# A change to a kernel

A Trainium2 kernel in raw Bass. Each change is traced through the code before it is run; then its result is given, and at the end why.

## The inputs

From the reference program:

~~~python
kernel_name = 'mk_adaln_d1_jaxref_r4_33bfbf'
_drawn_inputs = setup_inputs
def setup_inputs(seed: int=0):
    np.random.seed(seed)
    _w = jnp.asarray
    def _L0_attn_setup():
        import jax, jax.numpy as jnp
        import numpy as np
        EPS = 1.1920929e-07
        def _rms(x):
            return x * jax.lax.rsqrt(jnp.mean(x * x, axis=-1, keepdims=True) + EPS)
        key = jax.random.key(seed)
        k0, k1, k2, k3 = jax.random.split(key, 4)
        B, S, D, DFF = (4, 512, 512, 2048)
        x = jax.random.normal(k0, (B, S, D), dtype=jnp.float32)
        w_qkv = jax.random.normal(k1, (3 * D, D), dtype=jnp.float32) * 0.02
        w_swiglu = jax.random.normal(k2, (2 * DFF, D), dtype=jnp.float32) * 0.02
        w_out = jax.random.normal(k3, (D, DFF), dtype=jnp.float32) * 0.02
        return {'x': x, 'w_qkv': w_qkv, 'w_swiglu': w_swiglu, 'w_out': w_out}
    _L0_attn_in = _L0_attn_setup()
    def _L0_ffn_setup():
        import jax, jax.numpy as jnp
        import numpy as np
        K = 2
        def gelu(v):
            return jax.nn.gelu(v, approximate=False)
        key = jax.random.key(seed)
        ks = jax.random.split(key, 10)
        B, S, D, H, E = (4, 512, 512, 256, 8)
        SH = 2 * H
        u = lambda k_, shape, b: jax.random.uniform(k_, shape, jnp.float32, -b, b)
        return {'x': jax.random.normal(ks[0], (B, S, D), jnp.float32), 'gate_w': u(ks[1], (D, E), 1.0 / D), 'w1': u(ks[2], (E, D, H), 1.0 / D), 'b1': u(ks[3], (E, H), 1.0 / np.sqrt(D)), 'w2': u(ks[4], (E, H, D), 1.0 / H), 'b2': u(ks[5], (E, D), 1.0 / np.sqrt(H)), 'shared_w1': u(ks[6], (D, SH), 1.0 / D), 'shared_b1': u(ks[7], (SH,), 1.0 / np.sqrt(D)), 'shared_w2': u(ks[8], (SH, D), 1.0 / SH), 'shared_b2': u(ks[9], (D,), 1.0 / np.sqrt(SH))}
    _L0_ffn_in = _L0_ffn_setup()
    _L0_c = _w((lambda *s: np.random.randn(*s).astype(np.float32) * 0.05)(2, 512))
    _L0_wmod = _w((lambda *s: np.random.randn(*s).astype(np.float32) * 0.05)(512, 6 * 512) * 512 ** (-0.5))
    _d = {'L0_attn_x': _L0_attn_in['x'], 'L0_attn_w_qkv': _L0_attn_in['w_qkv'], 'L0_attn_w_swiglu': _L0_attn_in['w_swiglu'], 'L0_attn_w_out': _L0_attn_in['w_out'], 'L0_ffn_gate_w': _L0_ffn_in['gate_w'], 'L0_ffn_w1': _L0_ffn_in['w1'], 'L0_ffn_b1': _L0_ffn_in['b1'], 'L0_ffn_w2': _L0_ffn_in['w2'], 'L0_ffn_b2': _L0_ffn_in['b2'], 'L0_ffn_shared_w1': _L0_ffn_in['shared_w1'], 'L0_ffn_shared_b1': _L0_ffn_in['shared_b1'], 'L0_ffn_shared_w2': _L0_ffn_in['shared_w2'], 'L0_ffn_shared_b2': _L0_ffn_in['shared_b2'], 'L0_c': _L0_c, 'L0_wmod': _L0_wmod}
    _x0 = _d['L0_attn_x']
    _d['L0_attn_x'] = jax.random.normal(jax.random.fold_in(jax.random.key(seed), 1), (2, 2048, 512), dtype=_x0.dtype)
    del _x0
    return _d
def setup_inputs(seed=0):
    import zlib
    import numpy as np
    out = dict(_drawn_inputs(seed))
    spreads = {}
    factors = {'L0_attn_w_qkv': 8.0,
     'L0_attn_w_swiglu': 8.0,
     'L0_attn_w_out': 8.0,
     'L0_ffn_gate_w': 170.887,
     'L0_ffn_w1': 200.0,
     'L0_ffn_b1': 200.0,
     'L0_ffn_w2': 187.852,
     'L0_ffn_b2': 200.0,
     'L0_ffn_shared_w1': 200.0,
     'L0_ffn_shared_b1': 200.0,
     'L0_ffn_shared_w2': 200.0,
     'L0_ffn_shared_b2': 200.0}
    for name, (base, spread) in spreads.items():
        noise = np.random.default_rng([zlib.crc32(name.encode()), seed]).standard_normal(out[name].shape)
        drawn = base * np.exp(spread * noise) if base else spread * noise
        out[name] = jnp.asarray(drawn.astype(out[name].dtype))
    for name, factor in factors.items():
        out[name] = (out[name] * factor).astype(out[name].dtype)
    return out
~~~

## The kernel

This version passes the check below. Parts that the changes do not touch are left out, as marked.

~~~python
from collections import namedtuple
from contextlib import ExitStack
import math
import concourse.bass as bass
from concourse import mybir
F32 = mybir.dt.float32
F32R = mybir.dt.float32r
I32 = mybir.dt.int32
U32 = mybir.dt.uint32
ALU = mybir.AluOpType
ACT = mybir.ActivationFunctionType
AX_X = mybir.AxisListType.X
P = 128
TT = 512
LN_EPS = 1e-05
W_EPS = 1e-06
# ... lines 17 to 22 left out
KB = 1024
BASE = 16512
SIZE = 212832
V_SA, V_CA, V_GA, V_SB, V_CB, V_GB = range(6)
MOD_ORDER = (V_CA, V_SA, V_GA, V_SB, V_CB, V_GB)
def build(nc, x_tok, c, wmod, w_qkv, w_swi, w_sh, w_exp, b1s, b1r, b2p, b2s, gate_w, ident, tri, rank, tokid, ebase,
          thr, jota, steps, dues, jcol_in, list0, zrows, out):
    N, D = x_tok.shape
    NT = N // TT
    NC = D // P
    NB_SEQ = c.shape[1] // NC
    T_SEQ = NT // NB_SEQ
    E = gate_w.shape[1] // NC
    NSUB = TT // P
    NG = N // P
    G_SEQ = NG // NB_SEQ
# ... lines 39 to 46 left out
    MOE_W = w_sh.shape[2]
    NSLOT = (2 * N + E * (P - 1)) // P
# ... lines 49 to 56 left out
    E_PLACE = (32, 48, 64, 80, 0, 16, 96, 112)
# ... lines 58 to 65 left out
    mod_dram = nc.dram_tensor("mod_rows", (6, NB_SEQ, D), F32, kind="Internal").ap()
    ctx = ExitStack()
    with ctx:
        def at(name, kb, shape, dt=F32):
            return nc.alloc_sbuf_tensor_at(name, shape, dt, offset=BASE + int(kb * KB))
        def sem(name):
            return ctx.enter_context(nc.semaphore(name))
        def sems(suffix, names):
            return namedtuple("Sems", names)(*[sem(f"{n}_{suffix}") for n in names.split()])
# ... lines 75 to 77 left out
        e_t, W_t, kv_sum, den_t = [[at(f"{n}{i}", 4 * k + 2 * i, [P, D]) for i in range(2)]
# ... lines 79 to 81 left out
        w_t, kv_t = [[at(f"{n}{i}", 24 + 4 * k + 2 * i, [P, D]) for i in range(2)] for k, n in enumerate(("w_t", "kv_t"))]
# ... lines 83 to 99 left out
        xr = at("xr", 164, [P, 2 * NSUB, D])
        xc_hi = at("xc_hi", 180, [P, 2, D], F32R)
        xc_lo = at("xc_lo", 184, [P, 2, D], F32R)
        gain_a = [at(f"gain_a{q}", 188 + 4 * q, [P, D]) for q in range(NB_SEQ)]
        shift_a = [at(f"shift_a{q}", 190 + 4 * q, [P, D]) for q in range(NB_SEQ)]
        junk = [at(f"junk{i}", 200 + 2 * i, [P, D]) for i in range(2)]
# ... lines 106 to 112 left out
        ga_t = [at(f"ga_t{q}", 192 + 2 * q, [P, D]) for q in range(NB_SEQ)]
# ... lines 114 to 153 left out
        tri_t = sm("tri_t", [P, P])
        ident_t = sm("ident_t", [P, P])
        tab_at = small[0]
        tab = nc.alloc_sbuf_tensor_at("tab", [P, 2, NSLOT], I32, offset=BASE + tab_at)
        c_t = sm("c_t", [P, NC * NB_SEQ])
        c_e = sm("c_e", [P, NC * NB_SEQ])
# ... lines 160 to 165 stand in the diff
        r2_a = sm("r2_a", [P, 2, NSUB])
        ms_a = sm("ms_a", [P, 2, 2])
        sd_a = sm("sd_a", [P, 2, 2])
        rk_a = sm("rk_a", [P, 2, 2])
        u_a = sm("u_a", [P, 2])
        a_a = sm("a_a", [P, 2])
# ... lines 172 to 201 left out
        bank = [ctx.enter_context(nc.psum_tensor(f"bank{i}", [P, TT], F32)) for i in range(8)]
        b_qk, b_x = bank[6], bank[7]
# ... lines 204 to 210 left out
        set_ok = sem("set_ok")
        c_exp, c_silu = sem("c_exp"), sem("c_silu")
        mod_mm, mod_row, gain_ok, shift_ok = [sem(n) for n in ("mod_mm", "mod_row", "gain_ok", "shift_ok")]
        mod_st = sem("mod_st")
        x0_in, xa_in, x_in, r_in = sem("x0_in"), sem("xa_in"), sem("x_in"), sem("r_in")
        r_st, x1_st, out_st = sem("r_st"), sem("x1_st"), sem("out_st")
# ... lines 217 to 223 stand in the diff
        n2 = sems("norm_2", "h_ok x1_ok tr_ok hT_ok logit_mm rows_ok lt_mm d_ok th_ok mask_ok rk_mm pos_ok gt_ok gt_tr gr_ok "
                         "cnt_mm tab_ok")
        lst_st = sem("lst_st")
        b_in, tb_in, gs_in = sem("b_in"), sem("tb_in"), sem("gs_in")
        b2_ok, g_st = sem("b2_ok"), sem("g_st")
# ... lines 229 to 236 left out
        rt = sems("routed", "tr_ok xh_ok xl_ok up u1_ok u_ok gl_ok gt_ok gh_ok gl_lo dn og_ok gr_ok o_ok")
        PASS = {"b": 0, "c": 1, "s": 2}
# ... lines 239 to 244 left out
        def piece_of(i):
# ... lines 246 to 254 left out
            at_ = E_PLACE[e] * KB // 4 + part * 2 * MOE_W
            both = w_all[:, at_:at_ + 2 * MOE_W].rearrange("p (m k n) -> p m k n", k=2, n=n)
            return w_exp[e, part], both[:, :, 0, :], both[:, :, 1, :], MOE_W
        def part_of(h):
            k, two = h // 2, slice(h % 2 * 2, h % 2 * 2 + 2)
            cols = slice(k * D, (k + 1) * D)
            return raw_q[:, two, cols], w_blk[:, 1 + two.start:1 + two.stop, 0, cols], w_blk[:, 1 + two.start:1 + two.stop, 1, cols]
        SP_PIECES = 8
        def norm_bank(u):
            return b_x if u < LAST else bank[6]
        block = ctx.enter_context(nc.Block())
        @block.sync
        def _(sp):
# ... lines 268 to 276 left out
            def load_wmod(k):
                sp.dma_start(wmod_t[k % 3][:, :], wmod[MOD_ORDER[k]]).then_inc(wmod_in[k % 3], 16)
            def store_mod(k):
                sp.wait_ge(mod_row, k - 1)
                sp.dma_start(mod_dram[MOD_ORDER[k]], wmod_t[k % 3][0:NB_SEQ, 0:D]).then_inc(mod_st, 16)
            def store_y(g):
                sp.wait_ge(a.y_ok, g + 1)
# ... lines 284 to 289 left out
            load_wmod(0)
            load_wmod(1)
            sp.dma_start(xr[:, 0:1, :], rows_of(0)).then_inc(x0_in, 16)
            for dst, src in ((ident_t, ident), (tri_t, tri)):
                sp.dma_start(dst[:, :], src).then_inc(turn_in, 16)
            load_part(0)
            sp.dma_start(xr[:, 1:NSUB, :], rows_of(1, NSUB - 1)).then_inc(xa_in, 16)
            load_part(1)
            load_part(2)
# ... lines 299 to 318 stand in the diff
                    store_mod(g)
                if g == 3:
                    sp.wait_ge(mod_st, 16 * (2 * NB_SEQ + 2))
                    load_wmod(5)
                if g in (5, 6, 8, 10):
# ... lines 324 to 329 left out
                if g == NG - 4:
                    sp.wait_ge(mod_st, 16 * (2 * NB_SEQ + 4))
# ... lines 332 to 335 left out
            def load_bcast(dst, v, q):
                sp.dma_start(dst[:, :], mod_dram[v, q:q + 1, :].broadcast_to([P, D])).then_inc(bc_in, 16)
# ... lines 338 to 344 left out
            store_y(NG - 2)
            sp.wait_ge(a.tr_ok, NG)
            load_r(x_tok, 0)
            sp.wait_ge(a.rk_ok, NG)
            load_bcast(ga_t[0], V_GA, 0)
            load_bcast(ga_t[1], V_GA, 1)
            load_bcast(a1_t, V_CA, 0)
            load_bcast(b1_t, V_SA, 0)
            store_y(NG - 1)
            next_x("b", 1)
            for t in range(NT):
                nxt = ("b", t + 2) if t + 2 < NT else ("c", t + 2 - NT)
                next_x(*nxt)
                if t == T_SEQ - 1:
                    sp.wait_ge(r0_ok, NSUB * T_SEQ)
                    load_bcast(a1_t, V_CA, 1)
                    load_bcast(b1_t, V_SA, 1)
# ... lines 362 to 368 left out
            def second_norm_out(u):
                for g in range(NSUB):
                    sp.wait_ge(n2.h_ok, NSUB * u + g + 1)
# ... lines 372 to 380 left out
            def load_gain(q):
                sp.dma_start(gbs_t[q][:, :], mod_dram[V_GB, q:q + 1, :].broadcast_to([P, D])).then_inc(gs_in, 16)
# ... lines 383 to 452 left out
        def _(pool):
# ... lines 454 to 476 left out
            pool.wait_ge(a.mm, 3 * NG)
# ... lines 478 to 480 left out
            pool.wait_ge(y_st, 16 * NG)
# ... lines 482 to 520 left out
            def gather(j):
                if j >= NR:
                    pool.wait_ge(rt.tr_ok, j - NR + 1)
# ... lines 524 to 526 left out
            def scatter(j):
# ... lines 528 to 532 left out
                pool.indirect_dma_start(
                    out, bass.IndirectOffsetOnAxis(ap=ids_t[:, j:j + 1], axis=0), o_t[j % NO][:, :], None,
                    compute_op=ALU.add).then_inc(sc_st[j % NA], 16)
# ... lines 536 to 566 left out
        def _(pe):
# ... lines 568 to 581 left out
            def modulate(dst, k, lhs):
# ... lines 583 to 586 left out
                ins.then_inc(mod_mm, 1)
            bank_w, bank_e, bank_kv, bank_h = bank[0:4]
            def turn_group(g):
                pe.wait_ge(a.h_ok, g + 1)
                if g > 0:
                    pe.wait_ge(a.lo_ok, g)
                if 3 <= g < 7:
                    pe.wait_ge(mod_row, g - 2)
                for m in range(NC):
                    ins = nc.tensor.transpose(bank_h[:, m * P:(m + 1) * P], xr[:, g % (2 * NSUB), m * P:(m + 1) * P],
                                              ident_t[:, :])
                ins.then_inc(a.tr_ok, 1)
            def project(g, k):
                i = 3 * g + k
                if k == 0:
                    pe.wait_ge(a.lo_ok, g + 1)
                if i >= 4:
                    g4, k4 = (i - 4) // 3, (i - 4) % 3
                    if k4 == 2:
                        pe.wait_ge(a.kv_ok, g4 + 1)
                    else:
                        pe.wait_ge(a.we_ok, 2 * g4 + k4 + 1)
                for m in range(NC):
                    if g == 0 and m % 2 == 0:
                        pe.wait_ge(part_ok, 2 * k + m // 2 + 1)
                    tok = slice(m * P, (m + 1) * P)
                    ins = by_tokens(bank[4 + i % 4][:, :], xc_hi[:, g % 2, tok], xc_lo[:, g % 2, tok],
                                    w_blk[:, 1 + m, :, :], k * D, m == 0, m == NC - 1)
                ins.then_inc(a.mm, 1)
            def sums(g):
                pe.wait_ge(a.we_ok, 2 * g + 2)
                if g > 0:
                    pe.wait_ge(a.den_ok, g)
                for m in range(NC):
                    at_ = slice(m * P, (m + 1) * P)
                    ins = nc.tensor.transpose(bank_w[:, at_], w_t[g % 2][:, at_], ident_t[:, :])
                ins.then_inc(a.cum, 1)
                for m in range(NC):
                    at_ = slice(m * P, (m + 1) * P)
                    ins = nc.tensor.transpose(bank_e[:, at_], e_t[g % 2][:, at_], ident_t[:, :])
                ins.then_inc(a.cum, 1)
                pe.wait_ge(a.kv_ok, g + 1)
                if g > 0:
# ... lines 630 to 636 stand in the diff
            pe.wait_ge(c_silu, 2)
            modulate(bank[0][:, :], 0, same_rows(0))
            modulate(bank[1][:, :], 1, same_rows(0))
            pe.wait_ge(turn_in, 32)
            turn_group(0)
            for g in range(NG):
                project(g, 0)
                if g == 1:
                    pe.wait_ge(gain_ok, 1)
                    modulate(bank[0][:, :], 1, same_rows(1))
                if 0 < g and g + 1 < NG:
                    turn_group(g + 1)
                project(g, 1)
                if g == 0:
                    modulate(bank[2][:, :], 0, same_rows(1))
# ... lines 652 to 654 left out
                if g == 1:
                    pe.wait_ge(gain_ok, NB_SEQ)
                    pe.wait_ge(shift_ok, NB_SEQ)
# ... lines 658 to 660 left out
                if 1 <= g < 5:
                    pe.wait_ge(a.lo_ok, g + 2)
                    modulate(bank_h[0:NB_SEQ, :], g + 1, lambda m: c_t[:, m * NB_SEQ:(m + 1) * NB_SEQ])
            def up2(p, t, s):
# ... lines 665 to 668 left out
                first = NC * (NT * PASS[p] + t) if s == 0 else None
                for half in range(2):
# ... lines 671 to 674 left out
                    from_x(bank[4 + o % 3][:, :], w, half * QKV_W, first if half == 0 else None).then_inc(f.up, 1)
            def up1(t, s):
# ... lines 677 to 681 left out
                from_x(bank[4 + s % 2][:, :], w_shr[:, s, :, :], 0, NC * (NT * PASS["s"] + t) if s == 0 else None).then_inc(f.up, 1)
            def down(p, t, s, w, col, nb):
# ... lines 684 to 686 left out
                for g in range(NSUB):
                    if s == 0:
                        if t > 0:
                            pe.wait_ge(f.ev_ok, NSUB * (t - 1) + g + 1)
                        elif p != "b":
                            pe.wait_ge(ffn["b" if p == "c" else "c"].ev_ok, NSUB * LAST + g + 1)
                        elif g == 0:
                            pe.wait_ge(a.den_ok, NG)
                            pe.wait_ge(a.sum_ok, NG)
# ... lines 696 to 705 left out
            def rows_to_hT(u, g):
                pe.wait_ge(n2.h_ok, NSUB * u + g + 1)
# ... lines 708 to 711 left out
                ins.then_inc(n2.tr_ok, 1)
# ... lines 713 to 724 left out
            def ranks_of(u):
                pe.wait_ge(n2.mask_ok, u + 1)
                at_ = norm_bank(u)[:, 0:NSUB * E]
                nc.tensor.matmul(at_, tri_t[:, :], mask[:, :, :], start=True, stop=False)
                nc.tensor.matmul(at_, mean_w[:, :], prev[:, :, :], start=False, stop=True).then_inc(n2.rk_mm, 1)
# ... lines 730 to 734 left out
            pe.wait_ge(a.kv_ok, NG - 1)
            pe.wait_ge(a.we_ok, 2 * NG)
# ... lines 737 to 763 left out
            def slot_rows(j):
# ... lines 765 to 770 left out
                ins.then_inc(rt.tr_ok, 1)
# ... lines 772 to 869 left out
        def _(act):
            nc.scalar.preload_act_table_set(EXP_LN_SET)
            act.wait_ge(c_in, 16)
            nc.scalar.activation(c_e[:, :], c_t[:, :], ACT.Exp, scale=-1.0).then_inc(c_exp, 1)
            n_chain = [0]
            def then(ins):
                n_chain[0] += 1
                ins.then_inc(act_chain, 1)
                act.wait_ge(act_chain, n_chain[0])
            def split(ready, count):
                act.wait_ge(ready, count)
                for m in range(NC):
                    nc.scalar.activation(ch(x_hi, m), ch(x_t, m), ACT.Copy).then_inc(xh_ok, 1)
            def weights_hi(h):
                raw_, hi, _ = part_of(h)
                act.wait_ge(part_in[h // 2], 16)
                ins = nc.scalar.activation(hi, raw_, ACT.Copy).then_inc(part_hi, 1)
# ... lines 887 to 889 left out
            def take_shift(q):
                act.wait_ge(mod_mm, 2 * (q + 1))
                nc.scalar.activation(shift_a[q][:, :], bank[1 if q == 0 else 0][:, :], ACT.Copy).then_inc(shift_ok, 1)
            def columns_hi(g):
                act.wait_ge(a.tr_ok, g + 1)
                if g >= 2:
                    act.wait_ge(a.mm, 3 * (g - 1))
                nc.scalar.activation(xc_hi[:, g % 2, :], bank[3][:, :], ACT.Copy).then_inc(a.hi_ok, 1)
            def square_h(g):
                act.wait_ge(a.h_ok, g + 1)
                act.wait_ge(a.sq_ok, g)
                nc.scalar.activation(junk[0][:, :], xr[:, g % (2 * NSUB), :], ACT.Square,
                                     accum_out=ss_a[:, g // NSUB % 2, g % NSUB:g % NSUB + 1]).then_inc(a.sq_ok, 1)
            def seed_spread(t, first=0, end=NSUB):
                act.wait_ge(a.va_ok, t + 1 if (t, first) == (0, 0) else t + 2)
                then(nc.scalar.activation(sv_a[:, 0, first:end], va_a[:, t % 2, first:end], ACT.Ln))
                nc.scalar.activation(sv_a[:, 0, first:end], sv_a[:, 0, first:end], ACT.Exp, scale=-0.5).then_inc(a.sv_ok, 1)
            def seed_root(t):
                act.wait_ge(a.sq_ok, NSUB * (t + 1))
                act.wait_ge(a.r_ok, t)
                then(nc.scalar.activation(sv_a[:, 1, :], ss_a[:, t % 2, :], ACT.Ln, bias=eps_rms, scale=1.0 / D))
                nc.scalar.activation(sv_a[:, 1, :], sv_a[:, 1, :], ACT.Exp, scale=-0.5).then_inc(a.ss_ok, 1)
            def square(g, k):
                i = 3 * g + k
                act.wait_ge(a.mm, i + 1)
                act.wait_ge(a.ms_ok, 2 * g + k)
                nc.scalar.activation(junk[1][:, :], bank[4 + i % 4][:, :], ACT.Square,
                                     accum_out=ms_a[:, g % 2, k:k + 1]).then_inc(a.ms_ok, 1)
            def seed(g):
                act.wait_ge(a.ms_ok, 2 * g + 2)
                act.wait_ge(a.r_ok, g // NSUB + 1)
                then(nc.scalar.activation(sd_a[:, g % 2, :], ms_a[:, g % 2, :], ACT.Ln, bias=eps_rms,
                                          scale=r2_a[:, g // NSUB % 2, g % NSUB:g % NSUB + 1]))
                nc.scalar.activation(sd_a[:, g % 2, :], sd_a[:, g % 2, :], ACT.Exp, scale=-0.5).then_inc(a.seed_ok, 1)
            def exponential(g, k, dst):
                i = 3 * g + k
                act.wait_ge(a.rk_ok, g + 1)
                if g >= 2:
                    act.wait_ge(a.cum, 3 * (g - 2) + k + 1)
# ... lines 929 to 947 stand in the diff
                then(nc.scalar.activation(rec_t[:, :], den_t[g % 2][:, :], ACT.Ln, scale=SEED_SCALE))
                nc.scalar.activation(rec_t[:, :], rec_t[:, :], ACT.Exp, scale=-1.0,
                                     bias=seed_shift).then_inc(a.rec_ok, 1)
            def take_row(k):
                act.wait_ge(mod_mm, k + 3)
                nc.scalar.activation(wmod_t[k % 3][0:NB_SEQ, 0:D], bank[3][0:NB_SEQ, :], ACT.Copy).then_inc(mod_row, 1)
            seed_spread(0, 0, 1)
# ... lines 955 to 960 left out
            seed_spread(0, 1, NSUB)
            weights_hi(4)
            weights_hi(5)
            square_h(0)
            for g in range(NG):
                square(g, 0)
                if g + 1 < NG:
                    columns_hi(g + 1)
                if g == 0:
                    for n in range(1, NSUB):
                        square_h(n)
                    seed_root(0)
# ... lines 973 to 985 stand in the diff
                exponential(g, 1, e_t)
# ... lines 987 to 994 stand in the diff
                    split(x_in, 16)
            def block_bc(p, t, s):
                f = ffn[p]
                act.wait_ge(f.up, 2 * (NB * t + s) + 1)
                nc.scalar.activation(act_t[:, s % 2, :], bank[4 + 2 * s % 3][:, :], ACT.Silu).then_inc(f.act_ok, 1)
                act.wait_ge(f.s_ok, NB * t + s + 1)
                nc.scalar.activation(s_hi[:, s % 3, :], s_t[:, s % 2, :], ACT.Copy).then_inc(f.sh_ok, 1)
            def block_s(t, s):
# ... lines 1003 to 1006 left out
                nc.scalar.activation(s_t[:, s % 2, :], bank[4 + s % 2][:, :], ACT.Gelu,
                                     bias=b1s_t[:, s:s + 1]).then_inc(f.act_ok, 1)
# ... lines 1009 to 1011 left out
                nc.scalar.activation(s_hi[:, (NB_S * t + s) % 3, :], s_t[:, s % 2, :], ACT.Copy).then_inc(f.sh_ok, 1)
            def take_hT(u, g):
                act.wait_ge(n2.tr_ok, NSUB * u + g + 1)
# ... lines 1015 to 1017 left out
                nc.scalar.activation(rows(hT)[:, :, g * P:(g + 1) * P],
                                     norm_bank(u)[:, :].rearrange("p (m n) -> p m n", m=NC), ACT.Copy).then_inc(n2.hT_ok, 1)
            def take_logits(u):
                act.wait_ge(n2.logit_mm, u + 1)
                nc.scalar.activation(lg_rows[:, :], norm_bank(u)[0:E, :], ACT.Copy).then_inc(n2.rows_ok, 1)
            def take_gates(u):
# ... lines 1024 to 1026 left out
                nc.scalar.activation(gr_t[:, :], norm_bank(u)[0:GK, :], ACT.Copy).then_inc(n2.gr_ok, 1)
            def tanh(u):
                act.wait_ge(n2.d_ok, u + 1)
                nc.scalar.activation(th[:, :], m1[:, :], ACT.Tanh, scale=0.5).then_inc(n2.th_ok, 1)
            nc.scalar.preload_act_table_set(SILU_SET)
            for p in "bc":
                for t in range(NT):
                    for s in range(NB):
# ... lines 1035 to 1041 stand in the diff
                            if t >= 2 and s == 1:
                                tanh(t - 2)
                            if t >= 2 and s == 3:
                                take_gates(t - 2)
                            if 4 <= s < 8:
                                take_hT(t - 1, s - 4)
# ... lines 1048 to 1054 left out
            def take_gin(t):
# ... lines 1056 to 1060 left out
                nc.scalar.activation(gin[t % 2][:, :], graw[:, :], ACT.Copy).then_inc(gin_ok, 1)
# ... lines 1062 to 1085 left out
            bank_x, bank_g = bank[4:6], bank[0:2]
            def slot_x(j):
                act.wait_ge(rt.tr_ok, j + 1)
                if j >= 2:
                    act.wait_ge(rt.up, j - 1)
                nc.scalar.activation(xT_hi[:, j % 2, :], bank_x[j % 2][:, :], ACT.Copy).then_inc(rt.xh_ok, 1)
# ... lines 1092 to 1096 left out
            def slot_g(j):
# ... lines 1098 to 1100 left out
                nc.scalar.activation(gT_hi[:, j % 2, :], bank_g[j % 2][:, 0:H], ACT.Copy).then_inc(rt.gh_ok, 1)
            def slot_o(j):
# ... lines 1103 to 1105 left out
                nc.scalar.activation(p_t[j % 2][:, :], bank_o[j % 2][:, :], ACT.Copy,
                                     scale=gate_t[:, j:j + 1]).then_inc(rt.og_ok, 1)
            bank_o = bank[2:4]
# ... lines 1109 to 1123 left out
        def _(dve):
            nc.vector.memset(eps_ln, LN_EPS)
            nc.vector.memset(eps_rms, RMS_EPS)
            nc.vector.memset(seed_shift, math.log(SEED_SCALE))
            nc.vector.memset(mean_w[:, :], 1.0).then_inc(set_ok, 1)
            n_chain = [0]
            def then(ins):
                n_chain[0] += 1
                ins.then_inc(dve_chain, 1)
                dve.wait_ge(dve_chain, n_chain[0])
            dve.wait_ge(c_exp, 1)
            then(nc.vector.tensor_scalar(c_e[:, :], c_e[:, :], 1.0, None, ALU.add))
# ... lines 1136 to 1138 left out
            nc.vector.tensor_copy(c_b[:, :, :], c_t[:, :].rearrange("p (k o) -> p k o", o=1).broadcast_to(
                [P, NC * NB_SEQ, P])).then_inc(c_silu, 1)
# ... lines 1141 to 1152 left out
            def take_gain(q):
                dve.wait_ge(mod_mm, 1 + 2 * q)
                nc.vector.tensor_scalar(gain_a[q][:, :], bank[2 * q][:, :], 1.0, None, ALU.add).then_inc(gain_ok, 1)
            def statistics(g):
                if g == 0:
                    dve.wait_ge(x0_in, 16)
                else:
# ... lines 1160 to 1168 stand in the diff
                step = sqv[:, 0:dst.shape[1]]
                then(nc.vector.tensor_tensor(step, seed_, seed_, ALU.mult))
                then(nc.vector.scalar_tensor_tensor(out=step, in0=step, scalar=-0.5, in1=of, op0=ALU.mult, op1=ALU.mult))
                then(nc.vector.scalar_tensor_tensor(out=dst, in0=step, scalar=1.5, in1=seed_, op0=ALU.add, op1=ALU.mult))
            def spread(t, first=0, end=NSUB):
                dve.wait_ge(a.sv_ok, t + 1 if (t, first) == (0, 0) else t + 2)
                dve.wait_ge(a.va_ok, t + 1 if (t, first) == (0, 0) else t + 2)
                one_step(rs_a[:, t % 2, first:end], sv_a[:, 0, first:end], va_a[:, t % 2, first:end])
            def norm(g):
                t, n = g // NSUB, g % NSUB
                q = t // T_SEQ
                row = xr[:, g % (2 * NSUB), :]
                dve.wait_ge(gain_ok, q + 1)
                then(nc.vector.scalar_tensor_tensor(out=row, in0=row, scalar=mv_a[:, t % 2, n, 0:1], in1=gain_a[q][:, :],
                                                    op0=ALU.subtract, op1=ALU.mult))
                if g > 0:
                    dve.wait_ge(shift_ok, q + 1)
                    shift(g)
            def shift(g):
                t, n = g // NSUB, g % NSUB
                row = xr[:, g % (2 * NSUB), :]
                by = shift_a[t // T_SEQ] if g > 0 else bank[1]
                nc.vector.scalar_tensor_tensor(out=row, in0=row, scalar=rs_a[:, t % 2, n:n + 1], in1=by[:, :],
                                               op0=ALU.mult, op1=ALU.add).then_inc(a.h_ok, 1)
            def roots(t):
                dve.wait_ge(a.sq_ok, NSUB * (t + 1))
                pair = r_pair[:, t % 2, :, :]
                then(nc.vector.tensor_scalar(var_t[:, :], ss_a[:, t % 2, :], 1.0 / D, RMS_EPS, ALU.mult, ALU.add))
                dve.wait_ge(a.ss_ok, t + 1)
                one_step(rstd[:, :], sv_a[:, 1, :], var_t[:, :])
                nc.vector.tensor_copy(pair[:, :, 0], rstd[:, :])
                then(nc.vector.tensor_scalar(pair[:, :, 1], rstd[:, :], -1.0, None, ALU.mult))
                nc.vector.scalar_tensor_tensor(out=r2_a[:, t % 2, :], in0=rstd[:, :], scalar=1.0 / D, in1=rstd[:, :],
                                               op0=ALU.mult, op1=ALU.mult).then_inc(a.r_ok, 1)
            def columns_lo(g):
                dve.wait_ge(a.hi_ok, g + 1)
                nc.vector.tensor_tensor(xc_lo[:, g % 2, :], bank[3][:, :], xc_hi[:, g % 2, :].bitcast(F32),
                                        ALU.subtract).then_inc(a.lo_ok, 1)
            def scales(g):
                t, n = g // NSUB, g % NSUB
                dve.wait_ge(a.r_ok, t + 1)
                dve.wait_ge(a.ms_ok, 2 * g + 2)
                then(nc.vector.tensor_scalar(u_a[:, :], ms_a[:, g % 2, :], r2_a[:, t % 2, n:n + 1], RMS_EPS, ALU.mult,
                                             ALU.add))
                dve.wait_ge(a.seed_ok, g + 1)
# ... lines 1214 to 1218 left out
                nc.vector.scalar_tensor_tensor(out=rk_a[:, g % 2, :], in0=b_a[:, :], scalar=1.5, in1=y0_a[:, :],
                                               op0=ALU.add, op1=ALU.mult).then_inc(a.rk_ok, 1)
            def k_times_v(g):
                t, n = g // NSUB, g % NSUB
                dve.wait_ge(a.mm, 3 * g + 3)
                dve.wait_ge(a.we_ok, 2 * g + 1)
                if g >= 2:
                    dve.wait_ge(a.cum, 3 * (g - 1))
                nc.vector.scalar_tensor_tensor(out=kv_t[g % 2][:, :], in0=bank[4 + (3 * g + 2) % 4][:, :],
                                               scalar=r_pair[:, t % 2, n, 0:1], in1=w_t[g % 2][:, :], op0=ALU.mult,
                                               op1=ALU.mult).then_inc(a.kv_ok, 1)
            def in_chunks(t):
                return t[:, :].rearrange("p (c n) -> p c n", c=NC)
            def denominator(g):
                dve.wait_ge(a.cum, 3 * g + 1)
                dve.wait_ge(a.den_ok, g)
                for m in range(NC):
                    at_ = slice(m * P, (m + 1) * P)
                    from_ = W_EPS if g % G_SEQ == 0 else W_t[(g - 1) % 2][:, (m + 1) * P - 1:(m + 1) * P]
                    ins = nc.vector.tensor_tensor_scan(W_t[g % 2][:, at_], bank[0][:, at_], tri_t[:, :], from_, ALU.add,
                                                       ALU.bypass)
                then(ins)
# ... lines 1241 to 1246 stand in the diff
                if g >= 3:
                    dve.wait_ge(y_st, 16 * (g - 2))
                y = y_t[g % 3][:, :]
                n_chain[0] += 1
                nc.vector.tensor_tensor(den_t[g % 2][:, :], den_t[g % 2][:, :], rec_t[:, :], ALU.mult).then_inc(dve_chain, 1)
                then(nc.vector.tensor_tensor(y, kv_sum[g % 2][:, :], rec_t[:, :], ALU.mult))
                nc.vector.scalar_tensor_tensor(out=y, in0=den_t[g % 2][:, :], scalar=2.0, in1=y, op0=ALU.subtract,
                                               op1=ALU.mult, reverse0=True).then_inc(a.y_ok, 1)
            then(statistics(0))
            deviations(0, 0, 1)
            spread(0, 0, 1)
            take_gain(0)
            norm(0)
            weights_lo(0)
            dve.wait_ge(mod_mm, 2)
# ... lines 1262 to 1266 left out
            for g in range(1, NSUB):
                ins = statistics(g)
# ... lines 1269 to 1272 left out
            spread(0, 1, NSUB)
            norm(1)
            columns_lo(1)
            norm(2)
            norm(3)
            roots(0)
            scales(0)
            for m in range(NSUB):
                ins = statistics(NSUB + m)
            then(ins)
            deviations(1)
            take_gain(1)
            for g in range(1, NG):
                t, n = g // NSUB + 1, g % NSUB
                k_times_v(g - 1)
                if g >= 2:
# ... lines 1289 to 1315 stand in the diff
                f = ffn[p]
                dve.wait_ge(f.up, 2 * (NB * t + s) + 2)
                dve.wait_ge(f.act_ok, NB * t + s + 1)
                nc.vector.tensor_tensor(s_t[:, s % 2, :], act_t[:, s % 2, :], bank[4 + (2 * s + 1) % 3][:, :],
                                        ALU.mult).then_inc(f.s_ok, 1)
# ... lines 1321 to 1323 left out
            def token_stats():
# ... lines 1325 to 1327 left out
                for g in range(NSUB):
                    ins = nc.vector.bn_aggr(mv[:, g, :], stat[:, g, :])
                then(ins)
                then(nc.vector.tensor_scalar(var_t[:, :], mv[:, :, 1], LN_EPS, None, ALU.add))
                then(nc.vector.tensor_scalar(half_t[:, :], var_t[:, :].bitcast(I32), 1, None, ALU.logical_shift_right))
                then(nc.vector.tensor_scalar(rstd[:, :].bitcast(I32), half_t[:, :], -1.0, float(RSQRT_MAGIC),
                                             ALU.mult, ALU.add))
                for _ in range(3):
# ... lines 1336 to 1338 left out
                    then(nc.vector.scalar_tensor_tensor(out=rstd[:, :], in0=sqv[:, :], scalar=1.5, in1=rstd[:, :],
                                                        op0=ALU.add, op1=ALU.mult))
# ... lines 1341 to 1353 left out
            def rows_for_c(q):
                dve.wait_ge(bc_in, 16 * (10 + 4 * q))
                fix_gain(gb_t, tmp[0])
                then(nc.vector.tensor_scalar(cb1[:, :], cb1[:, :], 1.0, None, ALU.add))
                then(nc.vector.tensor_tensor(gbb[:, :], gbb[:, :], gb_t[:, :], ALU.mult))
            def first_residual(t, g):
# ... lines 1360 to 1363 left out
                then(nc.vector.tensor_tensor(r_t[:, g, :], r_t[:, g, :], b1_t[:, :], ALU.add))
                nc.vector.tensor_tensor(r_t[:, g, :], r_t[:, g, :], z[:, :], ALU.add).then_inc(r0_ok, 1)
            def gain_and_add(f, t, gain):
                before = n_chain[0]
                for g in range(NSUB + 1):
# ... lines 1369 to 1374 left out
                    if g >= 1:
                        dve.wait_ge(dve_chain, before + g)
                        nc.vector.tensor_tensor(r_t[:, g - 1, :], r_t[:, g - 1, :], tmp[(g - 1) % 2][:, :],
                                                ALU.add).then_inc(f.ev_ok, 1)
# ... lines 1379 to 1385 left out
            def second_norm(u, g):
                if u > 0:
                    dve.wait_ge(hr_st, 16 * NSUB * u)
                    dve.wait_ge(n2.tr_ok, NSUB * (u - 1) + g + 1)
# ... lines 1390 to 1392 left out
                nc.vector.tensor_tensor(h, h, sbb[:, :], ALU.add).then_inc(n2.h_ok, 1)
                nc.vector.tensor_tensor(r_t[:, g, :], r_t[:, g, :], gbb[:, :], ALU.add).then_inc(n2.x1_ok, 1)
# ... lines 1395 to 1421 left out
            def positions(u):
# ... lines 1423 to 1429 left out
                at_ = pos_f[:, NSUB * u:NSUB * (u + 1), :]
# ... lines 1431 to 1437 left out
                nc.vector.tensor_copy(pos[:, :], at_.rearrange("p s k -> p (s k)")).then_inc(n2.pos_ok, 1)
# ... lines 1439 to 1466 left out
            def slots_of_experts():
# ... lines 1468 to 1475 left out
                then(nc.vector.tensor_tensor_scan(cum_e[:, :], nt_e[:, :], nt_e[:, :], 0.0, ALU.add, ALU.bypass))
# ... lines 1477 to 1483 left out
            def places():
                for k, first in enumerate((E_PLACE[0] * KB // 4, 0)):
# ... lines 1486 to 1488 left out
                    then(nc.vector.tensor_scalar(tab_f[:, 2 + k, :], tab_f[:, 2 + k, :], float(first), None, ALU.add))
# ... lines 1490 to 1495 left out
                then(nc.vector.scalar_tensor_tensor(out=m1[:, 0:1], in0=m1[:, 0:1], scalar=float(REGION // P),
                                                    in1=jcol[:, 0:1], op0=ALU.mult, op1=ALU.add))
# ... lines 1498 to 1504 left out
            def order_of_additions():
                dve.wait_ge(tb_in, 16)
                first, last = [b_x[0:1, (2 + k) * P:(2 + k) * P + NSLOT] for k in range(2)]
                for d in range(1, NA):
                    due, meet, meet_2 = due_t[:, d - 1, d:], meet_t[:, d:], meet_t2[:, d:]
                    then(nc.vector.tensor_copy(meet, first[:, d:]))
                    then(nc.vector.tensor_tensor(meet, meet, last[:, 0:NSLOT - d], ALU.is_le))
                    then(nc.vector.tensor_copy(meet_2, first[:, 0:NSLOT - d]))
                    then(nc.vector.tensor_tensor(meet_2, meet_2, last[:, d:], ALU.is_le))
                    then(nc.vector.tensor_tensor(meet, meet, meet_2, ALU.mult))
                    then(nc.vector.scalar_tensor_tensor(out=due, in0=meet, scalar=16.0, in1=due, op0=ALU.mult,
                                                        op1=ALU.add))
                nc.vector.tensor_scalar(due_t[:, :, :], due_t[:, :, :], 16, None, ALU.add).then_inc(due_ok, 1)
# ... lines 1518 to 1521 left out
                                        ALU.subtract).then_inc(b2_ok, 1)
            for p in "bc":
                for t in range(NT):
                    for s in range(NB):
                        block_bc(p, t, s)
# ... lines 1527 to 1532 stand in the diff
                            if t == T_SEQ and s == 2:
                                rows_for_b(1)
                            if s == 2:
                                dve.wait_ge(r_in, 16 * (t + 1))
                                token_stats()
# ... lines 1538 to 1546 left out
            bank_x, bank_u, bank_g, bank_o = bank[4:6], bank[6:8], bank[0:2], bank[2:4]
# ... lines 1548 to 1567 left out
            for t in range(NT):
                for s in range(NB_S):
# ... lines 1570 to 1584 left out
                    if (t, s) == (3, 1):
                        positions(LAST)
                        then(nc.vector.tensor_tensor(prev[:, 0, :], prev[:, 3, :], mask[:, 3, :], ALU.add))
# ... lines 1588 to 1601 left out
            def slot_u(j, e):
# ... lines 1603 to 1606 left out
                nc.vector.tensor_tensor(u, bank_u[j % 2][:, 0:H], b1r_t[:, bass.ds(e, H)],
                                        ALU.add).then_inc(rt.u1_ok, 1)
                dve.wait_ge(rt.u1_ok, j + 1)
                nc.vector.tensor_tensor(u, u, bank_u[j % 2][:, H:2 * H], ALU.add).then_inc(rt.u_ok, 1)
            def last_shared(g):
                nc.vector.tensor_tensor(late_rows[g][:, :], bank[g][:, :], gbs_t[1][:, :], ALU.mult).then_inc(left, 1)
            def last_residual(g):
                dve.wait_ge(left, g + 1)
                nc.vector.tensor_tensor(r_t[:, g, :], r_t[:, g, :], late_rows[g][:, :],
                                        ALU.add).then_inc(ffn["s"].ev_ok, 1)
# ... lines 1617 to 1622 left out
            def slot_o(j):
                if j >= 1:
                    dve.wait_ge(rt.o_ok, j)
                nc.vector.scalar_tensor_tensor(out=gb_row[:, :], in0=gbd_t[:, :], scalar=late_t[:, j:j + 1],
                                               in1=gbs_t[0][:, :], op0=ALU.mult, op1=ALU.add).then_inc(rt.gr_ok, 1)
# ... lines 1628 to 1662 left out
def kernel(**inputs):
# ... lines 1664 to 1667 left out
    B, S, D = x.shape
    nc_, n = D // P, B * S
    E, _, H = inputs["L0_ffn_w1"].shape
# ... lines 1671 to 1690 left out
    first = [32 * KB // 4 + e * 4096 for e in range(4)] + [0, 4096] + [96 * KB // 4, 112 * KB // 4]
# ... lines 1692 to 1727 left out
~~~

## The check

Each version is built for the chip and then run in the instruction-level simulator with its race detector on. The run must end, and the outputs must be finite and agree with the reference within bounds. A version can fail by a data race, a semaphore race, a deadlock, NaN or inf, wrong values, a read of memory that it has not written, or a refusal by the build. The simulator fills memory that was never written with NaN and refuses most reads of bytes that still belong to an earlier tile. The race detector takes semaphore waits and drains, with what follows from them, as order. Queue order serves between TensorE's matmuls and transposes, except in the row-tile case below; on another engine it does not order a compute instruction's write after an earlier compute instruction's read, whatever the distance. It also counts as data races, when nothing orders them, two engines on one PSUM bank and 32-partition quadrant, reads included; two matmuls from different row tiles of one tiling mode into one bank and quadrant; and two Pool instructions in which different Q7 cores both read or both write the same 16 partitions, the cores being counted from each operand's start partition. A wait on an engine's compute instruction covers its earlier compute instructions. Most reads of SBUF or PSUM bytes last written under another tensor's name are refused, padding included.

## Change 1, to the kernel above

~~~diff
--- before.py
+++ after.py
@@ -160,6 +160,8 @@
         stat_a = sm("stat_a", [P, 2, NSUB, 6])
         mv_a = sm("mv_a", [P, 2, NSUB, 2])
         rs_a = sm("rs_a", [P, 2, NSUB])
+        sum_t = at("sum_t", 199.125, [P, 2])
+        junk_2 = at("junk_2", 196, [P, D])
         va_a, sv_a = [at(n, 199 + i / 16, [P, 2, NSUB]) for i, n in enumerate(("va_a", "sv_a"))]
         ss_a = sm("ss_a", [P, 2, NSUB])
         r_pair = sm("r_pair", [P, 2, NSUB, 2])
@@ -217,7 +219,7 @@
         xh_ok, xl_ok = sem("xh_ok"), sem("xl_ok")
         y_st, hT_st, pad_st = sem("y_st"), sem("hT_st"), sem("pad_st")
         hr_st = sem("hr_st")
-        a = sems("first", "h_ok va_ok sv_ok sq_ok ss_ok r_ok tr_ok hi_ok lo_ok mm ms_ok seed_ok rk_ok we_ok kv_ok cum den_ok sum_ok rec_ok y_ok")
+        a = sems("first", "h_ok mv_ok va_ok sv_ok sq_ok ss_ok r_ok tr_ok hi_ok lo_ok mm ms_ok seed_ok rk_ok we_ok kv_ok cum den_ok sum_ok rec_ok y_ok")
         act_chain, pool_chain, dve_chain = sem("act_chain"), sem("pool_chain"), sem("dve_chain")
         ffn = {p: sems(p, "up act_ok s_ok sh_ok sl_ok dn ev_ok") for p in "bcs"}
         bc_in, r0_ok = sem("bc_in"), sem("r0_ok")
@@ -299,20 +301,22 @@
             load_wmod(2)
             sp.wait_ge(xa_in, 16)
             sp.dma_start(xr[:, NSUB:2 * NSUB, :], rows_of(NSUB, NSUB)).then_inc(xa_in, 16)
-            sp.wait_ge(gain_ok, NB_SEQ)
-            sp.wait_ge(shift_ok, NB_SEQ)
-            for q in range(NB_SEQ):
-                sp.dma_start(mod_dram[V_CA, q:q + 1, :], gain_a[q][0:1, :]).then_inc(mod_st, 16)
-                sp.dma_start(mod_dram[V_SA, q:q + 1, :], shift_a[q][0:1, :]).then_inc(mod_st, 16)
-            sp.wait_ge(mod_mm, 4)
-            load_wmod(3)
-            load_wmod(4)
             for g in range(NG):
                 if g + 2 * NSUB < NG:
                     sp.wait_ge(a.tr_ok, g + 1)
+                    sp.wait_ge(a.sq_ok, g + 1)
                     sp.wait_ge(xa_in, 16 * (2 + g))
                     sp.dma_start(xr[:, g % (2 * NSUB):g % (2 * NSUB) + 1, :],
                                  rows_of(g + 2 * NSUB)).then_inc(xa_in, 16)
+                if g == 1:
+                    sp.wait_ge(gain_ok, NB_SEQ)
+                    sp.wait_ge(shift_ok, NB_SEQ)
+                    for q in range(NB_SEQ):
+                        sp.dma_start(mod_dram[V_CA, q:q + 1, :], gain_a[q][0:1, :]).then_inc(mod_st, 16)
+                        sp.dma_start(mod_dram[V_SA, q:q + 1, :], shift_a[q][0:1, :]).then_inc(mod_st, 16)
+                    sp.wait_ge(mod_mm, 4)
+                    load_wmod(3)
+                    load_wmod(4)
                 if g >= 2:
                     store_y(g - 2)
                 if 2 <= g < 6:
@@ -630,7 +634,7 @@
                     pe.wait_ge(a.sum_ok, g)
                 for m in range(NC):
                     at_ = slice(m * P, (m + 1) * P)
-                    ins = nc.tensor.matmul(bank_kv[:, at_], kv_t[g % 2][:, at_], tri_t[:, :], start=True, stop=True)
+                    ins = nc.tensor.transpose(bank_kv[:, at_], kv_t[g % 2][:, at_], ident_t[:, :])
                 ins.then_inc(a.cum, 1)
             def same_rows(q):
                 return lambda m: c_b[:, m * NB_SEQ + q, :]
@@ -929,19 +933,17 @@
                     act.wait_ge(a.kv_ok, g - 1)
                 nc.scalar.activation(dst[g % 2][:, :], bank[4 + i % 4][:, :], ACT.Exp,
                                      scale=rk_a[:, g % 2, k:k + 1]).then_inc(a.we_ok, 1)
-            def sum_kv(g):
-                act.wait_ge(a.cum, 3 * (g + 1))
-                act.wait_ge(a.sum_ok, g)
-                if g >= 2:
-                    act.wait_ge(a.y_ok, g - 1)
-                if g % G_SEQ == 0:
-                    ins = nc.scalar.activation(kv_sum[g % 2][:, :], bank[2][:, :], ACT.Copy)
-                else:
-                    for m in range(NC):
-                        at_ = slice(m * P, (m + 1) * P)
-                        ins = nc.scalar.activation(kv_sum[g % 2][:, at_], bank[2][:, at_], ACT.Identity,
-                                                   bias=kv_sum[(g - 1) % 2][:, (m + 1) * P - 1:(m + 1) * P])
-                ins.then_inc(a.sum_ok, 1)
+            def spread_of(g):
+                t, n = g // NSUB, g % NSUB
+                row, mean_, var_ = xr[:, g % (2 * NSUB), :], mv_a[:, t % 2, n, 0:1], mv_a[:, t % 2, n, 1:2]
+                act.wait_ge(xa_in, 16 * (g - 2 * NSUB + 3))
+                act.wait_ge(a.h_ok, NSUB * (t - 1))
+                act.wait_ge(a.mv_ok, g - 2 * NSUB)
+                then(nc.scalar.activation(junk_2[:, :], row, ACT.Copy, accum_out=sum_t[:, 0:1]))
+                then(nc.scalar.activation(mean_, sum_t[:, 0:1], ACT.Copy, scale=1.0 / D))
+                then(nc.scalar.activation(sum_t[:, 1:2], sum_t[:, 0:1], ACT.Copy, scale=-1.0 / (D * math.sqrt(D))))
+                nc.scalar.activation(junk_2[:, :], row, ACT.Square, scale=1.0 / math.sqrt(D), bias=sum_t[:, 1:2],
+                                     accum_out=var_).then_inc(a.mv_ok, 1)
             def reciprocal(g):
                 act.wait_ge(a.den_ok, g + 1)
                 act.wait_ge(a.y_ok, g)
@@ -973,13 +975,14 @@
                 if g == 1:
                     take_shift(1)
                 t, n = g // NSUB + 1, g % NSUB
-                if t < NT and n == 0 and g > 0:
-                    seed_spread(t)
-                if t < NT and n in (1, 2):
-                    square_h(NSUB * t + 2 * n - 2)
-                    square_h(NSUB * t + 2 * n - 1)
-                    if n == 2:
-                        seed_root(t)
+                if g == 2:
+                    square_h(NSUB)
+                if 2 <= g < NG - NSUB + 1:
+                    square_h(g + NSUB - 1)
+                if g > 0 and n == 0:
+                    seed_root(g // NSUB)
+                    if t < NT:
+                        seed_spread(t)
                 square(g, 1)
                 seed(g)
                 exponential(g, 0, w_t)
@@ -987,8 +990,9 @@
                 if g == 0:
                     seed_spread(1)
                 if g >= 1:
-                    sum_kv(g - 1)
                     reciprocal(g - 1)
+                if g + 2 * NSUB < NG:
+                    spread_of(g + 2 * NSUB)
                 if 1 <= g < 5:
                     take_row(g + 1)
                 if g == NG - 2:
@@ -1035,7 +1039,6 @@
                         block_bc(p, t, s)
                         if (p, t, s) == ("b", 0, 1):
                             nc.scalar.preload_act_table_set(EXP_LN_SET)
-                            sum_kv(NG - 1)
                             reciprocal(NG - 1)
                             nc.scalar.preload_act_table_set(SILU_SET)
                         if p == "c" and t >= 1:
@@ -1160,9 +1163,12 @@
                     dve.wait_ge(xa_in, 16 * (1 if g < NSUB else 2 if g < 2 * NSUB else g - 2 * NSUB + 3))
                 return nc.vector.bn_stats(stat_a[:, g // NSUB % 2, g % NSUB, :], xr[:, g % (2 * NSUB), :])
             def deviations(t, first=0, end=NSUB):
-                for n in range(first, end):
-                    ins = nc.vector.bn_aggr(mv_a[:, t % 2, n, :], stat_a[:, t % 2, n, :])
-                then(ins)
+                if t < 2:
+                    for n in range(first, end):
+                        ins = nc.vector.bn_aggr(mv_a[:, t % 2, n, :], stat_a[:, t % 2, n, :])
+                    then(ins)
+                else:
+                    dve.wait_ge(a.mv_ok, NSUB * (t - 1))
                 nc.vector.tensor_scalar(va_a[:, t % 2, first:end], mv_a[:, t % 2, first:end, 1], LN_EPS, None,
                                         ALU.add).then_inc(a.va_ok, 1)
             def one_step(dst, seed_, of):
@@ -1241,6 +1247,17 @@
                 dve.wait_ge(a.cum, 3 * g + 2)
                 nc.vector.scalar_tensor_tensor(out=den_t[g % 2][:, :], in0=bank[1][:, :], scalar=1.0, in1=W_t[g % 2][:, :],
                                                op0=ALU.add, op1=ALU.mult).then_inc(a.den_ok, 1)
+            def sum_kv(g):
+                dve.wait_ge(a.cum, 3 * (g + 1))
+                dve.wait_ge(a.sum_ok, g)
+                if g >= 2:
+                    dve.wait_ge(a.y_ok, g - 1)
+                for m in range(NC):
+                    at_ = slice(m * P, (m + 1) * P)
+                    from_ = 0.0 if g % G_SEQ == 0 else kv_sum[(g - 1) % 2][:, (m + 1) * P - 1:(m + 1) * P]
+                    ins = nc.vector.tensor_tensor_scan(kv_sum[g % 2][:, at_], bank[2][:, at_], tri_t[:, :], from_, ALU.add,
+                                                       ALU.bypass)
+                ins.then_inc(a.sum_ok, 1)
             def quotient(g):
                 dve.wait_ge(a.rec_ok, g + 1)
                 dve.wait_ge(a.sum_ok, g + 1)
@@ -1289,27 +1306,21 @@
                     quotient(g - 2)
                 if g == NG - 1:
                     split(0)
-                if t < NT:
-                    if n == 0:
-                        for m in range(2, NSUB):
-                            ins = statistics(NSUB * t + m)
-                        then(ins)
+                if n == 0:
+                    roots(g // NSUB)
+                    if t < NT:
                         deviations(t)
-                    elif n < 3:
-                        if n == 1:
-                            spread(t)
-                        norm(NSUB * t + 2 * n - 2)
-                        norm(NSUB * t + 2 * n - 1)
-                    else:
-                        if t + 1 < NT:
-                            for m in range(2):
-                                ins = statistics(NSUB * (t + 1) + m)
-                            then(ins)
-                        roots(t)
                 if g + 1 < NG:
                     columns_lo(g + 1)
                 scales(g)
                 denominator(g - 1)
+                sum_kv(g - 1)
+                if t < NT:
+                    if n == 0 or t == 1 and n == 1:
+                        spread(t)
+                    if g == 1:
+                        norm(NSUB)
+                    norm(g + NSUB)
             k_times_v(NG - 1)
             quotient(NG - 2)
             def block_bc(p, t, s):
@@ -1527,6 +1538,7 @@
                         if p == "b":
                             if t == 0 and s == 0:
                                 denominator(NG - 1)
+                                sum_kv(NG - 1)
                             if t == 0 and s == 2:
                                 quotient(NG - 1)
                                 rows_for_b(0)
~~~

### Trace

1. Hunks in order. Sizes: N=4096, D=512, NT=8, NSUB=4, NG=32, NC=4, NB_SEQ=2, G_SEQ=16.
 - New SBUF tensors `sum_t` (199.125 KiB, 8 bytes) and `junk_2` (196 KiB, 2 KiB).
 - New semaphore `a.mv_ok`.
 - SP: the row load also waits `a.sq_ok`. The `mod_dram` stores and `load_wmod(3)`, `load_wmod(4)` move to g == 1.
 - PE: the third part of `sums` becomes a transpose into bank 2.
 - ACT: `sum_kv` goes and `spread_of` comes (`xr`, `mv_a`, `sum_t`, `junk_2`). `square_h`, `seed_root` and `seed_spread` are rescheduled.
 - ACT tail: `sum_kv(NG - 1)` removed.
 - DVE: `deviations` for t >= 2 waits `mv_ok`. `sum_kv` becomes a scan, and `roots`, `spread` and `norm` are rescheduled. The tail gets `sum_kv(NG - 1)`.

2. Placement. `va_a` is at 199 and `sv_a` at 199.0625 KiB, 32 bytes each, so `sv_a` ends 96 bytes past 199. `sum_t` starts 128 bytes past 199. `shift_a[1]` is at 194 and ends at 196, where `junk_2` starts; it ends at 198. `junk[0]` starts at 200. No printed tensor lies in 196..198, but several placements are left out, so the gap rests on printed lines only. `ga_t` covers 192..196 and misses it.

3. Does transpose plus scan equal the old product with `tri_t`? The old matmul gave kv_t.T @ tri, a prefix sum over 128 tokens on feature partitions. The new one gives kv_t.T in bank 2, and `tensor_tensor_scan(..., ALU.add, ALU.bypass)` sums along the tokens. This is the form `denominator` uses on bank 0. The carry is column (m+1)*128-1 of the previous group, with 0.0 at g = 0 and 16. The scan has one PSUM input and one SBUF input, within the PSUM page's limit of one PSUM tensor input. The four transposes overwrite the bank whole and accumulate nothing, so `has_written` bits do not matter. The arithmetic agrees.

4. `sum_kv` hazards on DVE. Queue order is not enough there. The carry read needs `sum_kv(g-1)` complete: `dve.wait_ge(a.sum_ok, g)`. The same wait covers overwriting the buffer that the previous scan read as carry. Overwriting `kv_sum[g % 2]` after `quotient(g-2)` read it: `a.y_ok, g - 1`. In trip g DVE issues `quotient(g-2)` before `sum_kv(g-1)`, which needs y_ok g-2, so there is no self-wait. `quotient(g-2)` needs sum_ok g-1, given by trip g-1. For PE, `pe.wait_ge(a.sum_ok, g)` holds bank 2 until the DVE read is complete.

5. Can `sum_kv(g-1)` block PE? It waits cum 3g. The third part of `sums(g-1)` waits kv_ok g, which `k_times_v(g-1)` gives at the top of DVE trip g. Its den_ok and sum_ok waits for g-1 come from trip g-1. The call to `sums` in the PE loop is left out, but `denominator(g-1)` just before already needed the first part of that call. The tail follows the same shape: `sum_kv(31)` needs cum 96, and `down` waits `a.sum_ok, NG`.

6. Row loads. The load of row g+8 goes to slot g%8. Earlier users of the slot include norm(g) (covered through `tr_ok`), PE's transpose (`tr_ok`) and `square_h(g)` (`a.sq_ok, g + 1`). That last wait is needed for the first loads. Squares: ACT trip 0 reaches sq_ok 4, trip 2 issues 4 and 5, trip 3 issues 6, and trip 28 issues 31. After trip g the count is g+4. SP trip 4 needs 5, which trip 2 gave. SP trip 0 needs 1, from before the loop.

7. Is `spread_of` fed? In ACT trip g it handles row g+8 and waits xa_in 16*(g+3). Counts: two early loads give 32, and trip 0 gives 48. Each load waits `16 * (2 + g)` first, so no partial counts mix. Trip 23 handles row 31 at 16*26, issued by SP trip 23. The count matches.

8. Cycle test for the first trips.
 - ACT 0 needs SP load 0 (tr_ok 1, sq_ok 1) and h_ok 4 from the DVE prologue. If the stores still stood before the loop, SP would wait on `take_shift(1)` in ACT 1, behind ACT 0. They stand after load 1, so ACT 1's `spread_of(9)` is fed too.
 - SP load 2 follows gain_ok 2, shift_ok 2 and mod_mm 4. `take_shift(1)` comes early in ACT 1 and PE issues the fourth modulation in its trip 1, so ACT 2 is fed.
 - SP 2 then waits y_ok 1 (`quotient(0)`, DVE 2, needing rec_ok 1 from ACT 1) and mod_row 1 (ACT 1). Load 3 follows for ACT 3.
 - SP 3 waits y_ok 2 and mod_row 2, both met from ACT 2. mod_st is then 4+2 stores, 96, and `load_wmod(5)` goes.
 - PE `turn_group(4)` waits mod_row 2 from the end of ACT 2, which needs only tr_ok 3.
 No cycle closes. The waits for g in (5, 6, 8, 10) are left out.

9. `mv_a` reuse. `spread_of(8..11)` overwrites tile 0's entries. The readers are norm(0..3) and `deviations(0)`; h_ok 4 comes from norm(3) and covers DVE's earlier ones. For rows 12..15 it is h_ok 8, norm(7), issued in DVE trip 3, while ACT reaches that in trip 4. It closes.

10. Inside `spread_of`. Copy gives the sum S, then mean = S/D, then -S/(D*sqrt(D)). Square of row/sqrt(D) plus that bias, summed, is sum((x-mean)^2)/D, the biased variance that `deviations` takes. Each intermediate goes through `then`. The Square's `junk_2` and `sum_t[:, 1:2]` use is settled before the next call by `a.mv_ok, g - 2 * NSUB`. The accumulator adds the results along the free dim by the Trainium skill's page on ScalarE activation tables, so the accumulator form is legal. The in-place norm of row 8 comes at DVE trip 4, after mv_ok 4.

11. Trip 4 in detail. ACT: square_h(7) gives sq_ok 8; `seed_root(1)` waits 8 and r_ok 1; `seed_spread(2)` waits va_ok 4. DVE: `k_times_v(3)`, `quotient(2)`, `roots(1)` (sq_ok 8, ss_ok 2), then `deviations(2)` waits mv_ok 4 from ACT 3 and gives va_ok 4. `seed(4)` and `scales(4)` need r_ok 2, given. `spread(2)` needs sv_ok 4: seeds 0a, 0b, 1 and 2 make four. At g=24, `deviations(7)` waits mv_ok 24, which ACT trip 23 reaches. At g=28, `seed_root(7)` waits sq_ok 32, reached by square_h(31) just before.

12. Supply of norms. Prologue 0..3; trip 1 gives 4 and 5; trip g gives g+4, ending at trip 27 with 31. `turn_group(g+1)` wants h_ok g+2, held since earlier trips. `square_h(g+3)` in ACT g wants h_ok g+4, which DVE trip g-1 gives (h_ok g+4). Trip 1's `spread(1)` needs sv_ok 3 from ACT 0.

13. Are the double buffers still safe? `ss_a[0]` is rewritten by square_h(8) in ACT 5; `seed_root(1)` waited r_ok 1, so `roots(0)` had read it. `ss_a[1]` is rewritten in ACT 9, and `seed(4)` waited r_ok 2. `r2_a[0]` is rewritten by `roots(2)` in DVE 8; `scales(3)` waited seed_ok 4, so ACT's reads are over. `sv_a[:, 0]` is rewritten after va_ok of `deviations(t)`, which follows `spread(t-1)` on DVE. `rs_a` and `sqv` reuse is separated by many `then` waits.

14. After the phase, DMA into `xr` space through `load_r` follows `store_y(NG - 2)`, y_ok 31, hence rec_ok 31 from ACT trip 31. That is past square_h(31) and the last `junk_2` write. The later reuse is ordered.

15. Weighing. The riskiest new accesses are ACT's writes into `mv_a` and its reads of freshly loaded rows; `act.wait_ge(a.h_ok, NSUB * (t - 1))`, the `xa_in` wait and `a.mv_ok` close them. The moved SP block avoids the one cycle that threatened. What remains is the unprinted occupant, if any, of 196..198 KiB and SP's unprinted waits. The forecast is that the version passes.

Verdict before the run: it passes the check (chance of passing: 81 in 100).

### Result

The version passed the check. It also gave the right result on a Trainium2 chip.

## Why change 1 passed

A near version failed with a data race:

~~~text
RaceCondition: Single-core race (core 0)
WRITE(xr_90) without proper synchronization with prior op READ(xr_90) which is Activation instruction #14, but this WRITE is only synchronized with Activation instructions through #4. The current op is SDMA packets on HWDGE queue of SP (qSPDynamicHW) engines 0,1,2,3,4,5,6,7,8,9,10,11,12,13,14,15 (#12 on engine 0).
Prior Instruction I-18586 : ACT Activation wait:S[sq_ok_first]>=0 out=[dt.float32@junk0_97_set:[[512, 128], [1, 512]], dt.float32@ss_a_168_set:[[8, 128], [1, 1]]] in=[dt.float32@xr_90_set:[[4096, 128], [1, 512]], 0, 1, 0] func=ActivationFunctionType.Square  update:S[sq_ok_first]++1
[cut]
~~~

From that version to this one:

~~~diff
--- before.py
+++ after.py
@@ -162,4 +162,5 @@
         rs_a = sm("rs_a", [P, 2, NSUB])
         sum_t = at("sum_t", 199.125, [P, 2])
+        junk_2 = at("junk_2", 196, [P, D])
         va_a, sv_a = [at(n, 199 + i / 16, [P, 2, NSUB]) for i, n in enumerate(("va_a", "sv_a"))]
         ss_a = sm("ss_a", [P, 2, NSUB])
@@ -304,4 +305,5 @@
                 if g + 2 * NSUB < NG:
                     sp.wait_ge(a.tr_ok, g + 1)
+                    sp.wait_ge(a.sq_ok, g + 1)
                     sp.wait_ge(xa_in, 16 * (2 + g))
                     sp.dma_start(xr[:, g % (2 * NSUB):g % (2 * NSUB) + 1, :],
@@ -937,9 +939,9 @@
                 act.wait_ge(xa_in, 16 * (g - 2 * NSUB + 3))
                 act.wait_ge(a.h_ok, NSUB * (t - 1))
-                act.wait_ge(a.sq_ok, g - NSUB)
-                then(nc.scalar.activation(junk[0][:, :], row, ACT.Copy, accum_out=sum_t[:, 0:1]))
+                act.wait_ge(a.mv_ok, g - 2 * NSUB)
+                then(nc.scalar.activation(junk_2[:, :], row, ACT.Copy, accum_out=sum_t[:, 0:1]))
                 then(nc.scalar.activation(mean_, sum_t[:, 0:1], ACT.Copy, scale=1.0 / D))
                 then(nc.scalar.activation(sum_t[:, 1:2], sum_t[:, 0:1], ACT.Copy, scale=-1.0 / (D * math.sqrt(D))))
-                nc.scalar.activation(junk[0][:, :], row, ACT.Square, scale=1.0 / math.sqrt(D), bias=sum_t[:, 1:2],
+                nc.scalar.activation(junk_2[:, :], row, ACT.Square, scale=1.0 / math.sqrt(D), bias=sum_t[:, 1:2],
                                      accum_out=var_).then_inc(a.mv_ok, 1)
             def reciprocal(g):
~~~

From row 8 on the new kernel reads a row on ACT both before the norm, in `spread_of`, and after it, in `square_h`. The load of row 8 now stands at the top of SP's first trip, with no wait on ACT before it but `a.sq_ok, g + 1`, so the DMA that refills the `xr` slot is the tight place. Row g+8 goes into slot g%8, which `square_h(g)` still reads. At g = 0, `sp.wait_ge(a.tr_ok, g + 1)` covers only PE's transposes and, through h_ok, the norm. `square_h(0)` also waits h_ok, but ACT issues it after `columns_hi(0)`, which itself waits tr_ok 1, so tr_ok 1 says nothing about it. From row 5 on, tr_ok g+1 does reach `square_h(g)`, because `turn_group(g)` waits lo_ok g and so follows `columns_hi(g - 1)`, which ACT issues after `square_h(g)`. `sp.wait_ge(a.sq_ok, g + 1)` closes this.

The near version lacks that line. Its message names a Square into `junk0` with `wait:S[sq_ok_first]>=0`, which is `square_h(0)`, and an SP-queue DMA write of `xr`, synchronized with Activation only through #4 while the Square is #14. The write is likely the load of row 8 into slot 0. The rule is the checker's: a DMA's write needs a wait covering another engine's earlier read. The passing kernel before the change had no `sq_ok` wait there either. Its SP stood before the loop on `sp.wait_ge(shift_ok, NB_SEQ)`, which `take_shift(1)` in ACT trip 1 gives, behind squares 0 to 3. Its later squares ran in pairs of rows, three to five ACT trips ahead of the trip number of the load that refills their slot. The moved stores removed the first protection.

The trace in hindsight. The forecast was right. Step 6 decided it: it names `square_h(g)` as a reader of the slot and `a.sq_ok, g + 1` as its cover, the pair in the near version's message.

Step 6 is false in "After trip g the count is g+4": after trip 1 sq_ok is 4, not 5, and from trip 28 it stays 32. Step 8 is false in "which needs only tr_ok 3": ACT 2 runs `columns_hi(3)`, which waits tr_ok 4, and `take_row(3)` also waits mod_mm 6; PE trip 2 gives both, so no cycle follows.

Steps 2, 5, 8 and 14 leaned on left-out lines. The pass settles the use of 196 to 198 KiB and SP's unprinted waits for this check.

To carry over. When a row-buffer's consumer on one engine is rescheduled and a blocking wait is moved behind the loads on the loading queue, list every engine that reads the slot and check that the refill's waits cover each, not only the transposes.
